# A change to a kernel

A Trainium2 kernel in raw Bass. Each change is traced through the code before it is run; then its result is given, and at the end why.

## The inputs

From the reference program:

~~~python
kernel_name = 'mk_macaron_d1_jaxref_r8_71a774'
~~~

The reference program's inputs, by name, type and shape:

~~~text
L0_attn_x: float32 [2, 2048, 256]
L0_attn_conv_w: float32 [3, 256, 192]
L0_attn_conv_b: float32 [192]
L0_attn_wq: float32 [64, 8, 64]
L0_attn_bq: float32 [8, 64]
L0_attn_wk: float32 [64, 8, 64]
L0_attn_bk: float32 [8, 64]
L0_attn_wv: float32 [64, 8, 64]
L0_attn_bv: float32 [8, 64]
L0_attn_wo: float32 [8, 64, 64]
L0_attn_bo: float32 [64]
L0_attn_proj_w: float32 [64, 256]
L0_attn_proj_b: float32 [256]
L0_ffn_gate_up_proj: float32 [8, 352, 256]
L0_ffn_down_proj: float32 [8, 256, 176]
L0_ffn_router_w: float32 [8, 256]
~~~

## The kernel

This version passes the check below. Parts that the changes do not touch are left out, as marked.

~~~python
from contextlib import ExitStack
import numpy as np
import concourse.bass as bass
from concourse import mybir
ALU = mybir.AluOpType
ACT = mybir.ActivationFunctionType
AX = mybir.AxisListType
F32 = mybir.dt.float32
F32R = mybir.dt.float32r
BF16 = mybir.dt.bfloat16
I32 = mybir.dt.int32
P = 128
BATCH, SEQ, D = 2, 2048, 256
TOKENS = BATCH * SEQ
TILES = TOKENS // P
DC = D // P
E, TOPK = 8, 2
H = 176
GU = 2 * H
HW = H // 2
HC = ((0, HW), (HW, HW))
EW = DC * GU + 2 * D
SLOT_TILES = (TOPK * TOKENS + E * (P - 1)) // P
SLOT_TILES += SLOT_TILES % 2
TAPS, W = 3, 64
NH, KD = 8, 64
SCALE = float(KD) ** -0.5
# ... lines 28 to 33 stand in the diff
BATCHED = 4
EPS = 1e-5
MAGIC = 12582912.0
RSQRT_SEED = float(0x5F3759DF)
MASKED = -1e9
class Overlay:
    def __init__(self, tensor):
        self.tensor, self.at = tensor, 0
    def take(self, rows, n, width):
        first, self.at = self.at, self.at + n * width
        return self.tensor[0:rows, first:self.at].rearrange("p (n w) -> p n w", w=width)
class Steps:
    def __init__(self, eng, sem, gate=None):
        self.eng, self.sem, self.gate, self.n, self.loop = eng, sem, gate, 0, 0
    def did(self, instruction):
        instruction.then_inc(self.sem, 1)
        self.n += 1
    def wait(self):
        self.eng.wait_ge(self.sem, self.loop + self.n)
        if self.gate:
            self.eng.sem_inc(self.gate, 1)
    def enter(self, var, per_round):
        self.n0, self.per_round = self.n, per_round
        self.loop = var * per_round
    def leave(self, rounds):
        assert self.n == self.n0 + self.per_round, (self.n - self.n0, self.per_round)
        self.n, self.loop = self.n0 + rounds * self.per_round, 0
NEWTON = 1 + 3 * 4
def newton(eng, st, va, g, t):
    st.did(eng.tensor_scalar(g.bitcast(I32), va.bitcast(I32), -0.5, RSQRT_SEED, ALU.mult, ALU.add))
    st.wait()
    for _ in range(3):
        st.did(eng.tensor_tensor(t, g, g, ALU.mult))
        st.wait()
        st.did(eng.tensor_tensor(t, t, va, ALU.mult))
        st.wait()
        st.did(eng.tensor_scalar(t, t, -0.5, 1.5, ALU.mult, ALU.add))
        st.wait()
        st.did(eng.tensor_tensor(g, g, t, ALU.mult))
        st.wait()
def macaron_kernel(nc, x, conv_w, conv_b, wq, wk, wvT, wo, bq, bk, bo, proj_w, proj_b, gupT, dpT, rwT,
                   out, h_dram, y_dram):
    ctx = ExitStack()
    with ctx:
        def sb(name, shape, dt=F32):
            return ctx.enter_context(nc.sbuf_tensor(name, shape, dt))
        def pb(name, banks):
            return ctx.enter_context(nc.psum_tensor(name, [P, 512 * banks], F32))
        def sem(name):
            return ctx.enter_context(nc.semaphore(name))
# ... lines 84 to 87 left out
        rw_sb = sb("rw_sb", [P, DC * E])
        conv_sb = sb("conv_sb", [P, DC, TAPS * 3 * W])
        convb_sb = sb("convb_sb", [P, 1])
        wqk_sb = sb("wqk_sb", [P, NH * KD])
        bqk_sb = sb("bqk_sb", [P, 2, NH // 2])
        wvT_sb = sb("wvT_sb", [KD, NH, W + 1])
        wo_sb = sb("wo_sb", [KD, NH, W])
        wvo_hi = sb("wvo_hi", [P, NH * W], F32R)
        wvo_lo = sb("wvo_lo", [P, NH * W], F32R)
# ... lines 97 to 107 stand in the diff
        ident_bf = sb("ident_bf", [P, P], BF16)
        mask_bf = sb("mask_bf", [P, 4 * P], BF16)
        iota_i = sb("iota_i", [P, P], I32)
        iota_f = sb("iota_f", [P, P])
        part_i = sb("part_i", [P, 1], I32)
        part_f = sb("part_f", [P, 1])
        erank = sb("erank", [P, E])
        zeros = sb("zeros", [P, TILES * E])
        keep = sb("keep", [P, TILES])
        stats = sb("stats", [P, GROUP, 6])
        mv = sb("mv", [P, GROUP, 2])
# ... lines 119 to 125 stand in the diff
        lg2 = in_routing.take(P, TILES, E)
        tmp = in_routing.take(P, TILES, E)
        top = sb("top", [P, TOPK, TILES])
        pick = sb("pick", [P, TOPK, TILES])
        oh = sb("oh", [P, TOPK, TILES, E])
        sel_bf = sb("sel_bf", [P, TILES * E], BF16)
        wts = sb("wts", [P, TOPK, TILES])
        wtmp = sb("wtmp", [P, 2, TILES])
        tot = in_routing.take(P, E, TILES)
        cum = in_routing.take(P, E, TILES)
# ... lines 136 to 146 left out
        pr = sb("pr", [P, 2, NH, P])
# ... lines 148 to 152 left out
        RING = 4
        PAIRS = 4
        stage = sb("stage", [P, 2, RING], I32)
        in_experts = Overlay(shared)
        rows = in_experts.take(P, RING, D)
        rowsT_hi = sb("rowsT_hi", [P, 2, D], F32R)
        rowsT_lo = sb("rowsT_lo", [P, 2, D], F32R)
        gate = in_experts.take(P, 2, H)
        hid = in_experts.take(P, 2, H)
        hidT_hi = sb("hidT_hi", [HW, 2, 2 * P], F32R)
        hidT_lo = sb("hidT_lo", [HW, 2, 2 * P], F32R)
        y_sb = in_experts.take(P, RING, D)
        cstage = sb("cstage", [P, 2, PAIRS * TOPK], I32)
        cslots = cstage[:, :, :].rearrange("p a n -> p (a n)").rearrange("p (q k) -> p q k", k=TOPK)
# ... lines 167 to 173 stand in the diff
        qk = sb("qk", [P, 2, P])
# ... lines 175 to 183 stand in the diff
        moments = sb("moments", [P, 2, 2, 2])
        lnvar = sb("lnvar", [P, 2])
        arstd = sb("arstd", [P, 2])
        at = sb("at", [P, 2])
        shift = sb("shift", [P, 2])
# ... lines 189 to 197 stand in the diff
        phase = sem("phase")
# ... lines 199 to 205 stand in the diff
        high = sem("high")
        low = sem("low")
        first = {n: sem(f"first_{n}") for n in "normed transposed copied stored0 stored1".split()}
        last = {n: sem(f"last_{n}") for n in "g0 g1 g2 g3 combined gate".split()}
        x_in = [sem(f"x_in{g}") for g in range(GROUPS)]
        R = [dict() for _ in range(2)]
        for L in range(2):
            for n in ("picked", "diff", "expd", "counted", "tiles", "lanes", "numbered", "tabled", "table",
                      "gate_pool", "staged", "g0", "g1", "g2", "g3", "rowsT", "rowsT_hi", "rowsT_lo", "gu", "silu",
                      "hid", "hidT", "hidT_hi", "hidT_lo",
# ... lines 216 to 224 stand in the diff
        final = sem("final")
        passed_dve = sem("passed_dve")
        passed_pool = sem("passed_pool")
        ENGINES = 5
        block = ctx.enter_context(nc.Block())
        x_rows = x.rearrange("b s d -> (b s) d").rearrange("(i p) d -> p i d", p=P)
        out_rows = out.rearrange("b s d -> (b s) d").rearrange("(i p) d -> p i d", p=P)
        x_view = x_sb[:, :].rearrange("p (i d) -> p i d", d=D)
        w_view = w_lo[:, :].rearrange("p (e n) -> p e n", n=EW)
        loads = [(w_view[:, :, 0:DC * GU], gupT)]
        loads += [(w_view[0:HW, :, DC * GU + c * D:DC * GU + (c + 1) * D], dpT[o:o + w, :, :])
                  for c, (o, w) in enumerate(HC)]
        loads += [(conv_sb[:, :, :], conv_w), (convb_sb[:, 0:1], conv_b[0:2 * W, :]),
# ... lines 238 to 245 stand in the diff
                cols = bass.ds(e * EW + at, width)
                yield w_lo[0:rows_of, cols], w_hi[0:rows_of, cols], w_lo[0:rows_of, cols].bitcast(F32R)
        def x_tile(t):
            return x_sb[:, bass.ds(t * D, D)]
        def after(eng, sem, n):
            if not isinstance(n, int) or n > 0:
                eng.wait_ge(sem, n)
        FIRST_TURN, LOOP_FROM, LOOP_TO, LAST_TURN = -GATHER, 8, TILES - GATHER, TILES + POST
        FIRST_RSTD = 1 - COMBINE
        UNROLL = 4
        def turns(eng, turn, chain=None, per=0):
            for i in range(FIRST_TURN, LOOP_FROM):
                turn(i, i % UNROLL)
            with eng.Fori(0, (LOOP_TO - LOOP_FROM) // UNROLL) as j:
                if chain:
                    chain.enter(j, UNROLL * per)
                for u in range(UNROLL):
                    turn(LOOP_FROM + UNROLL * j + u, u)
            if chain:
                chain.leave((LOOP_TO - LOOP_FROM) // UNROLL)
            for i in range(LOOP_TO, LAST_TURN):
                turn(i, i % UNROLL)
# ... lines 268 to 278 left out
        def there(b):
            return not isinstance(b, int) or 0 <= b < TILES
# ... lines 281 to 286 left out
        def _(sp):
# ... lines 288 to 294 left out
            def store_first():
                with sp.Fori(0, GROUPS // 2) as j:
                    for k in range(2):
                        sp.wait_ge(first["normed"], GROUP * (2 * j + k + 1))
# ... lines 299 to 302 left out
            def store_second():
                with sp.Fori(0, TILES // 2) as j:
                    for q in range(2):
                        sp.wait_ge(T["routed"], 2 * j + q + 1)
                        sp.dma_start(h_dram[bass.ds((2 * j + q) * P, P), :], hr[:, q, :]
                                     ).then_inc(T[f"stored{q}"], 16)
                for q in range(2):
                    sp.wait_ge(T[f"stored{q}"], 16 * TILES // 2)
            def store_y(L):
                r = R[L]
                for u in range(RING):
                    sp.sem_inc(r[f"st{u}"], 16)
# ... lines 315 to 331 left out
            with sp.Fori(0, TILES // 2) as g:
                sp.wait_ge(final, 2 * (g + 1))
                sp.dma_start(out_rows[:, bass.ds(2 * g, 2), :], x_view[:, bass.ds(2 * g, 2), :]).then_inc(written, 16)
            sp.wait_ge(written, 16 * (TILES // 2))
        @block.gpsimd
        def _(pool):
            made_n = [0]
            def const_step(ins):
                ins.then_inc(made, 1)
                made_n[0] += 1
                pool.wait_ge(made, made_n[0])
# ... lines 343 to 348 left out
            const_step(pool.tensor_copy(ident_bf[:, :], ident[:, :]))
            const_step(pool.memset(mask_bf[:, :], 0.0))
            mask_rows = mask_bf[:, :].rearrange("p (h s) -> p h s", s=P)
            const_step(pool.affine_select(out=mask_rows, in_=mask_rows, compare_op=ALU.is_ge, fill=MASKED,
                                          base=0, pattern=[[0, 4], [-1, P]], channel_multiplier=1))
            const_step(pool.iota(iota_i[:, :], pattern=[[1, P]], base=0, channel_multiplier=0))
            const_step(pool.iota(part_i[:, :], pattern=[[0, 1]], base=0, channel_multiplier=1))
            const_step(pool.memset(zeros[:, :], 0.0))
            const_step(pool.memset(keep[:, :], 1.0))
# ... lines 358 to 364 stand in the diff
            def low_parts(first, last):
                with pool.Fori(first, last) as e:
                    for n, (whole, hi, lo) in enumerate(weight_parts(e)):
                        pool.wait_ge(high, 2 * e + n + 1)
                        pool.tensor_tensor(lo, whole, hi.bitcast(F32), ALU.subtract).then_inc(low, 1)
            def numbers(L):
                r = R[L]
                with pool.Fori(0, TILES // BATCHED // 2) as j:
                    for p in range(2):
                        pool.wait_ge(r["tiles"], 2 * j + p + 1)
                        for k in range(TOPK):
                            ins = pool.tensor_tensor(
# ... lines 377 to 380 left out
            def gather_rows(L):
                r = R[L]
                half = 2 * RING
                with pool.Fori(0, SLOT_TILES // half) as j:
                    for k in range(2):
                        pool.wait_ge(r["rowsT"], (2 * j + k) * RING + 1)
                        ids = tok_i[:, bass.ds((2 * j + k) * RING, RING)]
                        pool.tensor_copy(stage[:, k, :], ids).then_inc(r["staged"], 1)
                        pool.wait_ge(r["staged"], 2 * j + k + 1)
                        for u in range(RING):
                            pool.wait_ge(r["rowsT"], (2 * j + k) * RING + u + 1)
                            pool.sem_inc(r["gate_pool"], 1)
# ... lines 393 to 396 left out
            def gather_pairs(L, z):
                r = R[L]
                with pool.Fori(0, TILES // PAIRS // 2) as j:
                    for half in range(2):
                        first_tile = (2 * j + half) * PAIRS
                        pool.wait_ge(z["combined"], first_tile + 1)
                        pool.tensor_copy(cstage[:, half, :], slot_i[:, bass.ds(first_tile, PAIRS), :]
                                         .rearrange("p i k -> p (i k)")).then_inc(r["staged"], 1)
                        pool.wait_ge(r["staged"], SLOT_TILES // RING + 2 * j + half + 1)
                        for p in range(PAIRS):
                            pool.wait_ge(z["combined"], first_tile + p + 1)
                            pool.sem_inc(z["gate"], 1)
                            for k in range(TOPK):
                                pool.indirect_dma_start(
                                    out=yg[:, p, k, :], out_offset=None, in_=y_dram[:, :],
                                    in_offset=bass.IndirectOffsetOnAxis(
                                        ap=cstage[:, half, p * TOPK + k:p * TOPK + k + 1], axis=0)
                                ).then_inc(z[f"g{p}"], 16)
# ... lines 415 to 426 stand in the diff
                        pool.sem_inc(t["gate"], 1)
                        pool.tensor_copy(cslots[:, q, :], slot_i[:, bass.ds(b, 1), :]
                                         .rearrange("p a k -> p (a k)")).then_inc(t["stage"], 1)
                        pool.wait_ge(t["stage"], b + 1)
                        pool.sem_inc(t["gate"], 1)
                        for k in range(TOPK):
                            pool.indirect_dma_start(
# ... lines 434 to 440 stand in the diff
            numbers(0)
            end_phase(pool, 1)
            gather_rows(0)
            end_phase(pool, 2)
            attention()
            end_phase(pool, 3)
# ... lines 447 to 452 left out
        def _(a):
            def experts(r):
                a.sem_inc(r["rowsT_hi"], 2)
                a.sem_inc(r["hidT_hi"], 2)
                a.sem_inc(r["y_sb"], 2)
                def silu_s(p, s):
                    a.wait_ge(r["gu"], s + 1 + 2)
                    a.wait_ge(r["hid"], s + 1)
                    a.activation(gate[:, p, :], CC[:, 512 * p:512 * p + H], ACT.Silu).then_inc(r["silu"], 1)
                def rows_high(p, s):
                    a.wait_ge(r["rowsT"], s + 1 + RING)
                    a.wait_ge(r["gu"], s + 1)
                    a.activation(rowsT_hi[:, p, :], (A, B)[p][:, 0:D], ACT.Copy).then_inc(r["rowsT_hi"], 1)
                def hid_high(p, s):
                    a.wait_ge(r["hidT"], s + 1 + 2)
                    a.wait_ge(r["y"], s + 1)
                    a.activation(hidT_hi[:, p, :], (F, G)[p][0:HW, 0:2 * P], ACT.Copy).then_inc(r["hidT_hi"], 1)
# ... lines 470 to 486 left out
            def attention():
                t = T
                def turn(i, u):
                    if there(i + COMBINE - 1) or there(i - 3):
                        after(a, t["before"], upto(i + COMBINE))
                        after(a, t["after"], upto(i - 2))
                        a.activation(lnvar[:, :], moments[:, (u - 1) % 2, :, 1], ACT.Ln, bias=eps[:, 0:1]
                                     ).then_inc(a_steps.sem, 1)
                        a_steps.n += 1
                        a_steps.wait()
# ... lines 497 to 503 stand in the diff
                        after(a, t["logits"], b)
                        a.activation(hT_sb[:, 0, :], A[:, D:2 * D], ACT.Copy).then_inc(t["hT"], 1)
                    if there(i + 2):
                        a.wait_ge(t["qk"], i + 3)
                        a.activation(vst_hi[:, u % 2, :], B[:, P:2 * P], ACT.Copy).then_inc(t["vhi"], 1)
                    if there(i + 4):
                        b, q = i + 4, u % 2
                        a.wait_ge(t["rstd"], i - FIRST_RSTD + 1)
                        after(a, t["xT"], b - 1)
                        a.activation(ha[:, q, :], x_tile(b), ACT.Identity, bias=shift[:, 0:1], scale=arstd[:, 0:1]
                                     ).then_inc(t["normed"], 1)
                    if there(i - 3):
                        b, q = i - 3, (u - 3) % 2
                        a.wait_ge(t["rstd"], i - FIRST_RSTD + 1)
                        after(a, t["hrT"], b - 1)
                        after(a, t[f"stored{q}"], 8 * (b - q))
                        a.activation(hr[:, q, :], x_tile(b), ACT.Identity, bias=shift[:, 1:2], scale=arstd[:, 1:2]
                                     ).then_inc(t["routed"], 1)
                    if there(i - 1):
                        a.wait_ge(t["prT"], i)
                        for half, done in enumerate(("prT_even", "prT_odd")):
# ... lines 525 to 530 stand in the diff
                        if there(i - 4):
                            a.wait_ge(t["hrT"], i - 3)
                        after(a, t["halo"], b - 1)
                        a.activation(xT[:, q, :, TAPS - 1:], A[:, 0:D].rearrange("p (c n) -> p c n", c=DC),
                                     ACT.Copy).then_inc(t["xT_sb"], 1)
                    if there(i):
                        a.wait_ge(t["max"], i + 1)
# ... lines 538 to 544 stand in the diff
                a.wait_ge(wprep, 2)
                a.activation(wvo_hi[:, :], A[:, :], ACT.Copy).then_inc(wprep, 1)
                a.activation(wvo_sum[:, :], B[0:W + 1, 0:W], ACT.Copy).then_inc(wprep, 1)
                a.preload_act_table_set("natural_log_exp_and_others")
                a_steps = Steps(a, a_chain)
                turns(a, turn, a_steps, 1)
            def first_copies():
                def copy(p, t):
                    a.wait_ge(first["transposed"], t + 1)
                    a.activation(hT_sb[:, p, :], (A, B)[p][:, 0:D], ACT.Copy).then_inc(first["copied"], 1)
# ... lines 555 to 559 left out
                with a.Fori(0, E) as e:
                    for p in range(2):
                        copy(p, TILES - 2 * E + 2 * e + p)
                    for whole, hi, _ in weight_parts(e):
                        a.activation(hi, whole, ACT.Copy).then_inc(high, 1)
# ... lines 565 to 567 left out
            a.sem_inc(first["copied"], 2)
# ... lines 569 to 581 left out
        def _(v):
# ... lines 583 to 587 left out
            v.tensor_scalar(erank[:, :], iota_f[:, 0:E], -float(E), None, ALU.add).then_inc(const, 1)
# ... lines 589 to 592 left out
            def first_norm():
                for g in range(GROUPS):
# ... lines 595 to 597 left out
                    st.wait()
                    v.sem_inc(passed_dve, 1)
                    for u in range(GROUP):
                        st.did(v.bn_aggr(mv[:, u, :], stats[:, u, :]))
                    st.wait()
                    st.did(v.tensor_scalar(var[:, :], mv[:, :, 1], EPS, None, ALU.add))
                    st.wait()
# ... lines 605 to 607 left out
                    for u in range(GROUP):
                        if g >= 2:
                            v.wait_ge(first["transposed"], GROUP * (g - 2) + u + 1)
                        v.tensor_scalar(h_rings[g % 2][:, u, :], x_tile(GROUP * g + u), mv[:, u, 0:1],
                                        rstd[:, u:u + 1], ALU.subtract, ALU.mult).then_inc(first["normed"], 1)
            def add_experts(z, t, q, rows_in):
                v.wait_ge(z[f"g{q}"], rows_in)
                for k in range(TOPK):
                    st.did(v.scalar_tensor_tensor(out=x_tile(t), in0=yg[:, q, k, :], scalar=wts[:, k, bass.ds(t, 1)],
                                                  in1=x_tile(t), op0=ALU.mult, op1=ALU.add))
                    st.wait()
                v.sem_inc(z["combined"], 1)
            def last_sum():
                v.sem_inc(last["combined"], PAIRS)
                with v.Fori(0, TILES // PAIRS) as j:
                    st.enter(j, PAIRS * TOPK)
                    for q in range(PAIRS):
                        add_experts(last, PAIRS * j + q, q, 16 * TOPK * (j + 1))
                        v.sem_inc(final, 1)
                st.leave(TILES // PAIRS)
            def route(L, from_psum):
                r = R[L]
                def step(i):
                    st.did(i)
                    st.wait()
# ... lines 633 to 648 left out
                v.tensor_tensor(sel_bf[:, :].rearrange("p (i e) -> p i e", e=E), oh[:, 0, :, :], oh[:, 1, :, :],
                                ALU.add).then_inc(r["picked"], 1)
                v.tensor_tensor(wtmp[:, 1, :], top[:, 1, :], top[:, 0, :], ALU.subtract).then_inc(r["diff"], 1)
# ... lines 652 to 679 left out
                with v.Fori(0, TILES // BATCHED // 2) as j:
                    for p in range(2):
                        v.wait_ge(r["tabled"], 2 * j + p + 1)
                        at = bass.ds((2 * j + p) * BATCHED, BATCHED)
                        for where, onehot, width, done in ((stile, tile_oh, SLOT_TILES, "tiles"),
                                                           (slane, lane_oh, P, "lanes")):
                            for k in range(TOPK):
                                ins = v.tensor_tensor(
# ... lines 688 to 703 left out
            def experts(r):
                v.sem_inc(r["hid"], 2)
                v.sem_inc(r["rowsT_lo"], 2)
                v.sem_inc(r["hidT_lo"], 2)
# ... lines 708 to 712 left out
                def rows_low(p, s):
                    v.wait_ge(r["rowsT_hi"], s + 1 + 2)
                    v.tensor_tensor(rowsT_lo[:, p, :], (A, B)[p][:, 0:D], rowsT_hi[:, p, :].bitcast(F32),
                                    ALU.subtract).then_inc(r["rowsT_lo"], 1)
                def hid_low(p, s):
                    v.wait_ge(r["hidT_hi"], s + 1 + 2)
                    v.tensor_tensor(hidT_lo[:, p, :], (F, G)[p][0:HW, 0:2 * P], hidT_hi[:, p, :].bitcast(F32),
                                    ALU.subtract).then_inc(r["hidT_lo"], 1)
# ... lines 721 to 723 left out
                        rows_low((u + 1) % 2, s + 1)
                    if is_tile(s):
                        hid_s(u % 2, s)
                    if is_tile(s - 1):
                        hid_low((u - 1) % 2, s - 1)
                expert_steps(v, step)
# ... lines 730 to 739 stand in the diff
                        st.did(v.bn_stats(astats[:, 0, :], x_tile(b)))
                        st.wait()
                        v.sem_inc(passed_dve, 1)
                        v.bn_aggr(moments[:, u % 2, 0, :], astats[:, 0, :]).then_inc(t["before"], 1)
                    if there(i + 2):
                        v.wait_ge(t["conv"], i + 3)
                        v.tensor_scalar(qk[:, u % 2, :], B[:, 0:P], convb_sb[:, 0:1], None, ALU.add
                                        ).then_inc(t["qk"], 1)
# ... lines 748 to 767 stand in the diff
                                        negate=True).then_inc(t["max"], 1)
# ... lines 769 to 775 stand in the diff
                        st.wait()
# ... lines 777 to 790 stand in the diff
                        v.tensor_copy(lg[:, bass.ds(b, 1), :].rearrange("p a e -> p (a e)"), B[:, LG_AT:LG_AT + E]
                                      ).then_inc(t["lg"], 1)
                    if there(i + 1):
                        v.wait_ge(t["qkh"], i + 2)
# ... lines 795 to 817 stand in the diff
            route(0, True)
            end_phase(v, 1)
            experts(R[0])
            end_phase(v, 2)
            attention()
            end_phase(v, 3)
# ... lines 824 to 829 left out
        def _(pe):
            held_regs = [pe.alloc_register(f"weights_held{u}") for u in range(2)]
            next_regs = [pe.alloc_register(f"weights_next{u}") for u in range(RING)]
            def weights_vo():
                for h in range(NH):
                    for half in range(2):
                        i = pe.matmul(A[W * half:W * (half + 1), h * W:(h + 1) * W], wvT_sb[:, h, 0:W], wo_sb[:, h, :],
                                      start=True, stop=True)
                i.then_inc(wprep, 1)
                for h in range(NH):
                    i = pe.matmul(B[0:W + 1, 0:W], wvT_sb[:, h, :], wo_sb[:, h, :], start=(h == 0), stop=(h == NH - 1))
                i.then_inc(wprep, 1)
# ... lines 842 to 848 stand in the diff
                def turn(u, t):
                    pe.wait_ge(z["normed"], t + 1)
                    pe.wait_ge(z["copied"], t + 1)
                    for c in range(DC):
                        i = pe.transpose((A, B)[u % 2][:, c * P:(c + 1) * P],
                                         h_rings[u // GROUP][:, u % GROUP, c * P:(c + 1) * P], ident[:, :])
                    i.then_inc(z["transposed"], 1)
                def logits(p, t):
                    pe.wait_ge(z["copied"], t + 3)
                    for c in range(DC):
# ... lines 859 to 869 left out
            def route(L):
# ... lines 871 to 873 left out
                pe.matmul(B[:, 0:TILES * E], ones_bf[:, :], sel_bf[:, :], start=True, stop=True).then_inc(r["counted"], 1)
                pe.matmul(G[:, 0:SLOT_TILES], zeros[:, 0:P], zeros[:, 0:SLOT_TILES], start=True, stop=False,
                          skip_group_check=True)
                pe.sem_inc(r["tabled"], 2)
# ... lines 878 to 886 left out
                pe.matmul(G[:, 0:SLOT_TILES], zeros[:, 0:P], zeros[:, 0:SLOT_TILES], start=False, stop=True,
                          skip_group_check=True).then_inc(r["table"], 1)
            def experts(r):
                pe.sem_inc(r["rowsT"], RING)
                pe.sem_inc(r["gu"], 2)
                pe.sem_inc(r["hidT"], 2)
                pe.sem_inc(r["y"], 2)
# ... lines 894 to 904 left out
                def gate_up(u, s, e):
# ... lines 906 to 908 left out
                    for c in range(DC):
                        at = bass.ds(e + c * GU, GU)
# ... lines 911 to 923 left out
                def down(u, s, e):
# ... lines 925 to 927 left out
                    at = [bass.ds(e + DC * GU + c * D, D) for c in range(2)]
# ... lines 929 to 949 left out
                at = [held(reg) for reg in held_regs]
                for s in range(2):
                    step(s, s, 0, at[s], None)
                with pe.Fori(0, ROUNDS) as j:
                    at = [held(reg) for reg in held_regs + next_regs]
# ... lines 955 to 960 left out
                at = [held(reg) for reg in held_regs + next_regs]
# ... lines 962 to 964 left out
            def attention():
                t = T
                def turn(i, u):
                    if there(i + 2):
                        b, q = i + 2, u % 2
                        pe.wait_ge(t["xT_sb"], b + 1)
# ... lines 971 to 973 left out
                        pe.sem_inc(passed_pe, 1)
                        for k in range(TAPS):
                            for c in range(DC):
                                pe.matmul(B[W * c:W * (c + 1), P:2 * P], conv_sb[:, c, V_AT + k * W:V_AT + (k + 1) * W],
                                          xT[:, q, c, k:k + P], start=(k == 0), stop=(k == TAPS - 1),
                                          skip_group_check=True)
                        for c in range(DC):
                            for k in range(TAPS):
                                x = pe.matmul(B[:, 0:P], conv_sb[:, c, k * P:(k + 1) * P], xT[:, q, c, k:k + P],
                                              start=(c == 0 and k == 0), stop=(c == DC - 1 and k == TAPS - 1))
                        x.then_inc(t["conv"], 1)
                    if there(i):
                        pe.wait_ge(t["qkh_sb"], i + 1)
                        after(pe, t["exp"], i)
                        for half in range(2):
                            pe.matmul(SS[:, 512 * half:512 * (half + 1)], ident_bf[:, :], mask_bf[:, :],
                                      start=True, stop=False, skip_group_check=True)
                        for h in range(NH):
                            lo, at_h, m = KD * (h % 2), HEAD_AT[h], h // 2
# ... lines 993 to 1000 stand in the diff
                    if there(i + 3):
                        b, q = i + 3, (u + 3) % 2
                        pe.wait_ge(t["normed"], b + 1)
                        after(pe, t["xT_sb"], b)
                        after(pe, t["hT"], i - POST + 1)
                        for c in range(DC):
                            x = pe.transpose(A[:, c * P:(c + 1) * P], ha[:, q, c * P:(c + 1) * P], ident[:, :])
                        x.then_inc(t["xT"], 1)
                    if there(i - 4):
                        b, q = i - 4, u % 2
                        pe.wait_ge(t["routed"], b + 1)
                        after(pe, t["hT"], b)
                        if not there(i + 3):
                            pe.wait_ge(t["xT_sb"], TILES)
                        for c in range(DC):
                            x = pe.transpose(A[:, D + c * P:D + (c + 1) * P], hr[:, q, c * P:(c + 1) * P],
# ... lines 1017 to 1027 stand in the diff
                            pe.wait_ge(t["qkv"], i + 3)
                        after(pe, t["lg"], i - POST)
                        for c in range(DC):
                            x = pe.matmul(B[:, LG_AT:LG_AT + E], hT_sb[:, 0, c * P:(c + 1) * P],
                                          rw_sb[:, c * E:(c + 1) * E], start=(c == 0), stop=(c == DC - 1))
                        x.then_inc(t["logits"], 1)
                    if there(i - 1):
                        pe.wait_ge(t["vo_sb"], i + 1 if there(i) else i)
# ... lines 1036 to 1048 stand in the diff
                        pe.sem_inc(passed_pe, 1)
                        for m in range(4):
                            for n in range(2):
                                x = pe.matmul(CC[:, 512 * n + m * P:512 * n + (m + 1) * P],
# ... lines 1053 to 1059 stand in the diff
                        x.then_inc(t["vo"], 1)
                turns(pe, turn)
            pe.wait_ge(rw_in, 16)
            pe.wait_ge(const, 4)
            first_router()
            pe.wait_ge(loaded, 16 * len(loads))
            end_phase(pe, 0)
# ... lines 1067 to 1115 left out
~~~

## The check

Each version is built for the chip and then run in the instruction-level simulator with its race detector on. The run must end, and the outputs must be finite and agree with the reference within bounds. A version can fail by a data race, a semaphore race, a deadlock, NaN or inf, wrong values, a read of memory that it has not written, or a refusal by the build. The simulator fills memory that was never written with NaN and refuses most reads of bytes that still belong to an earlier tile.

## Change 1, to the kernel above

~~~diff
--- before.py
+++ after.py
@@ -28,6 +28,7 @@
 LG_AT = 3 * P
 V_AT = TAPS * 2 * W
 GATHER, COMBINE, POST = 8, 5, 5
+HEAD_STRIDE = 74
 HEAD_AT = [4 * (h % 2) + h // 2 for h in range(NH)]
 GROUP = 8
 GROUPS = TILES // GROUP
@@ -97,11 +98,8 @@
         bo_sb = sb("bo_sb", [W, 1])
         cbv_sb = sb("cbv_sb", [W + 1, 1])
         wvo_sum = sb("wvo_sum", [W + 1, W])
-        mha_bias = sb("mha_bias", [P, 1])
-        proj_sb = sb("proj_sb", [P, D])
-        projb_sb = sb("projb_sb", [33, D])
-        projb_parts = sb("projb_parts", [33, D], F32R)
-        ones_r = sb("ones_r", [33, P], F32R)
+        mha_bias = sb("mha_bias", [W, 1])
+        proj_sb = sb("proj_sb", [W + 1, D])
         ident = sb("ident", [P, P])
         before_bf = sb("before_bf", [P, P], BF16)
         ones_bf = sb("ones_bf", [P, P], BF16)
@@ -119,7 +117,7 @@
         var = sb("var", [P, GROUP])
         rstd = sb("rstd", [P, GROUP])
         nt = sb("nt", [P, GROUP])
-        shared = sb("shared", [P, 3584])
+        shared = sb("shared", [P, 3600])
         hT_sb = sb("hT_sb", [P, 2, D])
         lg = sb("lg", [P, TILES, E])
         in_routing = Overlay(shared)
@@ -167,7 +165,7 @@
         yg = sb("yg", [P, PAIRS, TOPK, D])
         in_attention = Overlay(shared)
         qkh = in_attention.take(P, NH, P)
-        vo = in_attention.take(P, 2, 512)
+        vo = in_attention.take(P, 2, NH * (W + 1)).rearrange("p q (h w) -> p q h w", w=W + 1)
         prT = in_attention.take(P, NH, P)
         ha = in_attention.take(P, 2, D)
         xT = sb("xT", [P, 2, DC, P + TAPS - 1])
@@ -175,9 +173,10 @@
         vst_hi = sb("vst_hi", [P, 2, P], F32R)
         vst_lo = sb("vst_lo", [P, 2, P], F32R)
         nmax = sb("nmax", [P, 2, NH])
-        psums = sb("psums", [P, 2, NH])
-        prec = sb("prec", [P, 2, NH])
-        mhaT = sb("mhaT", [P, P])
+        prec = sb("prec", [P, NH])
+        heads = sb("heads", [P, NH, W])
+        mha = sb("mha", [P, W])
+        mhaT = sb("mhaT", [W + 1, P])
         hr = sb("hr", [P, 2, D])
         eps = sb("eps", [P, 1])
         astats = sb("astats", [P, 2, 6])
@@ -189,9 +188,11 @@
         A = pb("A", 1)
         B = pb("B", 1)
         CC = pb("CC", 2)
-        F = pb("F", 1)
         SS = pb("SS", 2)
-        G = pb("G", 1)
+        FG = pb("FG", 2)
+        F, G = FG[:, 0:512], FG[:, 512:1024]
+        by_head = FG[:, 0:NH * HEAD_STRIDE].rearrange("p (h w) -> p h w", w=HEAD_STRIDE)
+        mha_ps, out_ps = FG[0:W, 640:768], FG[:, 768:1024]
         loaded = sem("loaded")
         made = sem("made")
         const = sem("const")
@@ -199,7 +200,6 @@
         dve = sem("dve")
         pool_steps = sem("pool_steps")
         wprep = sem("wprep")
-        projb = sem("projb")
         qk_scaled = sem("qk_scaled")
         a_chain = sem("a_chain")
         passed_pe = sem("passed_pe")
@@ -216,9 +216,9 @@
                       "y", "y_sb", "st0", "st1", "st2", "st3"):
                 R[L][n] = sem(f"r{L}_{n}")
         T = {n: sem(f"a_{n}") for n in (
-            "g0", "g1", "g2", "g3", "stage", "gate", "combined", "before", "after", "seed", "rstd", "normed", "xT",
-            "xT_sb", "halo", "conv", "qk", "vhi", "qkv", "qkh", "qkh_sb", "vo", "vo_sb", "scores", "max", "exp", "rec",
-            "norm", "prT", "prT_even", "prT_odd", "mha", "mhaT", "out", "res", "routed", "hrT", "hT", "logits", "lg",
+            "g0", "g1", "g2", "g3", "stage", "gate", "combined", "before", "after", "seed", "vo_ones", "rstd", "normed", "xT",
+            "xT_sb", "halo", "conv", "qk", "vhi", "qkv", "qkh", "qkh_sb", "vo", "vo_sb", "scores", "max", "exp",
+            "prT", "prT_even", "prT_odd", "ctx", "heads", "mha", "mha_ps", "mhaT", "out", "res", "routed", "hrT", "hT", "logits", "lg",
             "stored0", "stored1")}
         written = sem("written")
         rw_in = sem("rw_in")
@@ -238,8 +238,7 @@
                   (cbv_sb[0:W, :], conv_b[2 * W:3 * W, :]), (wqk_sb[0:W, :], wq), (wqk_sb[W:2 * W, :], wk),
                   (bqk_sb[:, 0, :], bq.rearrange("a (m p) -> p (a m)", p=P)),
                   (bqk_sb[:, 1, :], bk.rearrange("a (m p) -> p (a m)", p=P)), (wvT_sb[:, :, :], wvT),
-                  (wo_sb[:, :, :], wo), (bo_sb[:, :], bo), (proj_sb[0:W, :], proj_w), (proj_sb[W:2 * W, :], proj_w),
-                  (projb_sb[0:1, :], proj_b), (projb_sb[32:33, :], proj_b)]
+                  (wo_sb[:, :, :], wo), (bo_sb[:, :], bo), (proj_sb[0:W, :], proj_w), (proj_sb[W:W + 1, :], proj_b)]
         N_CONST = 11 + BATCH + 3
         def weight_parts(e):
             for rows_of, at, width in ((P, 0, DC * GU), (HW, DC * GU, 2 * D)):
@@ -358,7 +357,7 @@
             for b in range(1, BATCH + 1):
                 edge = b * TILES // BATCH - 1
                 const_step(pool.memset(keep[:, edge:edge + 1], 0.0))
-            const_step(pool.memset(mha_bias[:, :], 0.0))
+            const_step(pool.memset(mhaT[W:W + 1, :], 1.0))
             const_step(pool.memset(cbv_sb[W:W + 1, :], 1.0))
             const_step(pool.memset(eps[:, :], EPS))
             assert made_n[0] == N_CONST
@@ -415,12 +414,29 @@
             def attention():
                 t = T
                 def turn(i, u):
-                    if there(i - 1):
-                        q = (u - 1) % 2
-                        pool.wait_ge(t["rec"], i)
-                        pool.tensor_tensor(pr[:, q, :, :], pr[:, q, :, :],
-                                           prec[:, q, :].unsqueeze(2).to_broadcast([P, NH, P]),
-                                           ALU.mult).then_inc(t["norm"], 1)
+                    if there(i + COMBINE - 1) or there(i - 3):
+                        m = moments[:, (u - 1) % 2, :, :]
+                        pool.wait_ge(t["seed"], i - FIRST_RSTD + 1)
+                        pool.sem_inc(passed_pool, 1)
+                        steps.did(pool.tensor_scalar(at[:, :], m[:, :, 1], EPS, -0.5, ALU.add, ALU.mult))
+                        for other in (arstd, arstd):
+                            steps.wait()
+                            steps.did(pool.tensor_tensor(at[:, :], at[:, :], other[:, :], ALU.mult))
+                        steps.wait()
+                        steps.did(pool.tensor_scalar(at[:, :], at[:, :], 1.5, None, ALU.add))
+                        steps.wait()
+                        steps.did(pool.tensor_tensor(arstd[:, :], arstd[:, :], at[:, :], ALU.mult))
+                        steps.did(pool.tensor_scalar(shift[:, :], m[:, :, 0], -1.0, None, ALU.mult))
+                        steps.wait()
+                        pool.tensor_tensor(shift[:, :], shift[:, :], arstd[:, :], ALU.mult).then_inc(t["rstd"], 1)
+                    if there(i + 3):
+                        b, q = i + 3, (u + 3) % 2
+                        pool.wait_ge(t["xT_sb"], b + 1)
+                        after(pool, t["conv"], b)
+                        pool.sem_inc(passed_pool, 1)
+                        pool.tensor_tensor(xT[:, 1 - q, :, 0:TAPS - 1], xT[:, q, :, P:P + TAPS - 1],
+                                           keep[:, bass.ds(b, 1)].unsqueeze(2).to_broadcast([P, DC, TAPS - 1]),
+                                           ALU.mult).then_inc(t["halo"], 1)
                     b, q = i + GATHER, (u + GATHER) % PAIRS
                     if there(b):
                         after(pool, t["combined"], b - PAIRS + 1)
@@ -434,7 +450,9 @@
                                 out=yg[:, q, k, :], out_offset=None, in_=y_dram[:, :],
                                 in_offset=bass.IndirectOffsetOnAxis(ap=cslots[:, q, k:k + 1], axis=0)
                             ).then_inc(t[f"g{q}"], 16)
-                turns(pool, turn)
+                steps = Steps(pool, pool_steps, passed_pool)
+                pool.memset(vo[:, :, :, W:W + 1], 1.0).then_inc(t["vo_ones"], 1)
+                turns(pool, turn, steps, 6)
             low_parts(0, E - 3)
             end_phase(pool, 0)
             low_parts(E - 3, E)
@@ -497,7 +515,8 @@
                         a.activation(arstd[:, :], lnvar[:, :], ACT.Exp, scale=-0.5).then_inc(t["seed"], 1)
                     if there(i):
                         a.wait_ge(t["vo"], i + 1)
-                        a.activation(vo[:, u % 2, :], F[:, :], ACT.Copy).then_inc(t["vo_sb"], 1)
+                        a.activation(vo[:, u % 2, :, 0:W], F.rearrange("p (h w) -> p h w", w=W), ACT.Copy
+                                     ).then_inc(t["vo_sb"], 1)
                     if there(i - POST):
                         b = i - POST
                         a.wait_ge(t["hrT"], b + 1)
@@ -525,6 +544,10 @@
                             a.activation(prT[:, 4 * half:4 * half + 4, :],
                                          CC[:, 512 * half:512 * (half + 1)].rearrange("p (h n) -> p h n", h=4),
                                          ACT.Copy).then_inc(t[done], 1)
+                    if there(i - 2):
+                        a.wait_ge(t["mha_ps"], i - 1)
+                        after(a, t["out"], i - 2)
+                        a.activation(mhaT[0:W, :], mha_ps, ACT.Identity, bias=mha_bias[:, 0:1]).then_inc(t["mhaT"], 1)
                     if there(i + 3):
                         b, q = i + 3, (u + 3) % 2
                         a.wait_ge(t["xT"], b + 1)
@@ -538,7 +561,7 @@
                         after(a, t["prT"], i - 1)
                         for h in range(NH):
                             e = a.activation(pr[:, u % 2, h, :], SS[:, h * P:(h + 1) * P], ACT.Exp,
-                                             bias=nmax[:, u % 2, h:h + 1], accum_out=psums[:, u % 2, h:h + 1])
+                                             bias=nmax[:, u % 2, h:h + 1])
                         e.then_inc(t["exp"], 1)
                 a.activation(wqk_sb[0:W, :], wqk_sb[0:W, :], ACT.Copy, scale=SCALE).then_inc(qk_scaled, 1)
                 a.activation(bqk_sb[:, 0, :], bqk_sb[:, 0, :], ACT.Copy, scale=SCALE).then_inc(qk_scaled, 1)
@@ -730,10 +753,6 @@
             def attention():
                 t = T
                 def turn(i, u):
-                    if there(i - 1):
-                        q = (u - 1) % 2
-                        v.wait_ge(t["exp"], i)
-                        v.reciprocal(prec[:, q, :], psums[:, q, :]).then_inc(t["rec"], 1)
                     if there(i + COMBINE):
                         b, q = i + COMBINE, (u + COMBINE) % PAIRS
                         add_experts(t, b, q, 16 * TOPK // PAIRS * (b - q + PAIRS))
@@ -748,20 +767,6 @@
                         v.wait_ge(t["vhi"], i + 3)
                         v.tensor_tensor(vst_lo[:, u % 2, :], B[:, P:2 * P], vst_hi[:, u % 2, :].bitcast(F32),
                                         ALU.subtract).then_inc(t["qkv"], 1)
-                    if there(i + COMBINE - 1) or there(i - 3):
-                        m = moments[:, (u - 1) % 2, :, :]
-                        v.wait_ge(t["seed"], i - FIRST_RSTD + 1)
-                        st.did(v.scalar_tensor_tensor(out=at[:, :], in0=arstd[:, :], scalar=-0.5, in1=arstd[:, :],
-                                                      op0=ALU.mult, op1=ALU.mult))
-                        st.wait()
-                        st.did(v.scalar_tensor_tensor(out=at[:, :], in0=m[:, :, 1], scalar=EPS, in1=at[:, :],
-                                                      op0=ALU.add, op1=ALU.mult))
-                        st.wait()
-                        st.did(v.scalar_tensor_tensor(out=arstd[:, :], in0=at[:, :], scalar=1.5, in1=arstd[:, :],
-                                                      op0=ALU.add, op1=ALU.mult))
-                        st.wait()
-                        v.scalar_tensor_tensor(out=shift[:, :], in0=m[:, :, 0], scalar=-1.0, in1=arstd[:, :],
-                                               op0=ALU.mult, op1=ALU.mult).then_inc(t["rstd"], 1)
                     if there(i):
                         v.wait_ge(t["scores"], i + 1)
                         v.tensor_reduce(nmax[:, u % 2, :], SS[:, :].rearrange("p (h s) -> p h s", s=P), AX.X, ALU.max,
@@ -769,7 +774,7 @@
                     if there(i - 2):
                         b = i - 2
                         v.wait_ge(t["out"], b + 1)
-                        st.did(v.tensor_tensor(x_tile(b), x_tile(b), G[:, 0:D], ALU.add))
+                        st.did(v.tensor_tensor(x_tile(b), x_tile(b), out_ps, ALU.add))
                         st.wait()
                         v.sem_inc(t["res"], 1)
                         st.did(v.bn_stats(astats[:, 1, :], x_tile(b)))
@@ -777,14 +782,12 @@
                         v.sem_inc(passed_dve, 1)
                         v.bn_aggr(moments[:, u % 2, 1, :], astats[:, 1, :]).then_inc(t["after"], 1)
                     if there(i - 1):
-                        v.wait_ge(t["mha"], i)
-                        v.tensor_scalar(mhaT[:, :], F[:, 0:P], mha_bias[:, 0:1], None, ALU.add).then_inc(t["mhaT"], 1)
-                    if there(i + 3):
-                        b, q = i + 3, (u + 3) % 2
-                        v.wait_ge(t["xT_sb"], b + 1)
-                        after(v, t["conv"], b)
-                        v.tensor_scalar(xT[:, 1 - q, :, 0:TAPS - 1], xT[:, q, :, P:P + TAPS - 1],
-                                        keep[:, bass.ds(b, 1)], None, ALU.mult).then_inc(t["halo"], 1)
+                        v.wait_ge(t["ctx"], i)
+                        st.did(v.reciprocal(prec[:, :], by_head[:, :, W]))
+                        st.wait()
+                        v.tensor_tensor(heads[:, :, :], by_head[:, :, 0:W],
+                                        prec[:, :].unsqueeze(2).to_broadcast([P, NH, W]), ALU.mult
+                                        ).then_inc(t["heads"], 1)
                     if there(i - POST):
                         b = i - POST
                         v.wait_ge(t["logits"], b + 1)
@@ -795,23 +798,20 @@
                         v.tensor_tensor(qkh[:, :, :], CC[:, :].rearrange("p (m n) -> p m n", n=P),
                                         bqk_sb[:, :, :].rearrange("p a m -> p (a m)").unsqueeze(2)
                                         .to_broadcast([P, NH, P]), ALU.add).then_inc(t["qkh_sb"], 1)
-                v.tensor_copy(ones_r[:, :], ones_bf[0:33, :]).then_inc(projb, 1)
-                st.did(v.tensor_copy(projb_parts[:, :], zeros[0:33, 0:D]))
-                st.wait()
-                v.tensor_copy(projb_parts[0:1, :], projb_sb[0:1, :]).then_inc(projb, 1)
-                st.did(v.tensor_copy(projb_parts[32:33, :], projb_sb[32:33, :]))
-                st.wait()
-                v.tensor_tensor(projb_parts[32:33, :], projb_sb[32:33, :], projb_parts[32:33, :].bitcast(F32),
-                                ALU.subtract).then_inc(projb, 1)
+                    if there(i - 1):
+                        v.wait_ge(t["heads"], i)
+                        after(v, t["mha_ps"], i - 1)
+                        v.tensor_reduce(mha[:, :], heads[:, :, :].rearrange("p h w -> p w h"), AX.X, ALU.add
+                                        ).then_inc(t["mha"], 1)
                 st.did(v.memset(moments[:, :, :, :], 1.0))
                 v.memset(xT[:, 0, :, 0:TAPS - 1], 0.0).then_inc(const, 1)
                 v.wait_ge(wprep, 4)
                 v.tensor_tensor(wvo_lo[:, :], A[:, :], wvo_hi[:, :].bitcast(F32), ALU.subtract).then_inc(wprep, 1)
                 v.wait_ge(wprep, 6)
-                v.tensor_tensor(mha_bias[0:W, :], G[0:W, 0:1], bo_sb[:, :], ALU.add).then_inc(wprep, 1)
+                v.tensor_tensor(mha_bias[:, :], G[0:W, 0:1], bo_sb[:, :], ALU.add).then_inc(wprep, 1)
                 v.wait_ge(wprep, 7)
                 v.wait_ge(qk_scaled, 2)
-                turns(v, turn, st, TOPK + 1 + 3 + 2)
+                turns(v, turn, st, TOPK + 1 + 2 + 1)
             first_norm()
             end_phase(v, 0)
             v.wait_ge(loaded, 16 * len(loads))
@@ -842,7 +842,7 @@
                 pe.wait_ge(wprep, 4)
                 pe.matmul(G[0:W, 0:1], wvo_sum[:, :], cbv_sb[:, :], start=True, stop=True).then_inc(wprep, 1)
                 pe.wait_ge(wprep, 7)
-                pe.wait_ge(projb, 3)
+                pe.wait_ge(T["vo_ones"], 1)
                 pe.wait_ge(qk_scaled, 2)
             def first_router():
                 z = first
@@ -993,8 +993,12 @@
                             x = pe.matmul(SS[:, at_h * P:(at_h + 1) * P], qkh[lo:lo + KD, m, :],
                                           qkh[lo:lo + KD, 4 + m, :], start=False, stop=True, skip_group_check=True)
                         x.then_inc(t["scores"], 1)
+                    if there(i - 2):
+                        after(pe, t["res"], i - 2)
+                        pe.wait_ge(t["mha"], i - 1)
+                        pe.transpose(mha_ps, mha[:, :], ident[:, :]).then_inc(t["mha_ps"], 1)
                     if there(i - 1):
-                        pe.wait_ge(t["norm"], i)
+                        pe.wait_ge(t["exp"], i)
                         for h in range(NH):
                             x = pe.transpose(CC[:, h * P:(h + 1) * P], pr[:, (u - 1) % 2, h, :], ident[:, :])
                         x.then_inc(t["prT"], 1)
@@ -1017,11 +1021,8 @@
                                              ident[:, :])
                         x.then_inc(t["hrT"], 1)
                     if there(i - 2):
-                        after(pe, t["res"], i - 2)
                         pe.wait_ge(t["mhaT"], i - 1)
-                        pe.matmul(G[:, 0:D], mhaT[:, :], proj_sb[:, :], start=True, stop=False)
-                        pe.matmul(G[:, 0:D], ones_r[:, :], projb_parts[:, :], start=False, stop=True
-                                  ).then_inc(t["out"], 1)
+                        pe.matmul(out_ps, mhaT[:, :], proj_sb[:, :], start=True, stop=True).then_inc(t["out"], 1)
                     if there(i - POST):
                         pe.wait_ge(t["hT"], i - POST + 1)
                         if there(i + 2):
@@ -1036,13 +1037,12 @@
                         pe.wait_ge(t["prT_even"], i)
                         pe.wait_ge(t["prT_odd"], i)
                         pe.sem_inc(passed_pe, 1)
-                        for m in range(NH // 2):
-                            for half in range(2):
-                                h = 2 * m + half
-                                x = pe.matmul(F[W * half:W * (half + 1), 0:P],
-                                              vo[:, (u - 1) % 2, h * W:(h + 1) * W], prT[:, HEAD_AT[h], :],
-                                              start=(m == 0), stop=(m == NH // 2 - 1), skip_group_check=True)
-                        x.then_inc(t["mha"], 1)
+                        for h in range(NH):
+                            if h == NH - 1:
+                                after(pe, t["res"], i - 1)
+                            x = pe.matmul(by_head[:, h, 0:W + 1], prT[:, HEAD_AT[h], :], vo[:, (u - 1) % 2, h, :],
+                                          start=True, stop=True)
+                        x.then_inc(t["ctx"], 1)
                     if there(i + 1):
                         b, q = i + 1, (u + 1) % 2
                         pe.wait_ge(t["qkv"], b + 1)
@@ -1053,7 +1053,7 @@
                                               wqk_sb[W * n:W * (n + 1), m * P:(m + 1) * P], qk[W * n:W * (n + 1), q, :],
                                               start=True, stop=True)
                         x.then_inc(t["qkh"], 1)
-                        after(pe, t["mhaT"], i)
+                        after(pe, t["heads"], i)
                         after(pe, t["vo_sb"], i + 1)
                         for n, (part, weights) in enumerate(((vst_hi, wvo_hi), (vst_hi, wvo_lo), (vst_lo, wvo_hi))):
                             x = pe.matmul(F[:, :], part[:, q, :], weights[:, :], start=(n == 0), stop=(n == 2))
~~~

### Trace

**Step 1. The hunks, in order.**
- Constants: `HEAD_STRIDE = 74` is added.
- SBUF: `mha_bias` becomes [W,1] and `proj_sb` [W+1,D]. The `projb` tensors and `ones_r` go.
- `shared` grows to 3600 columns. `vo` becomes [P,2,NH,W+1].
- `psums` goes. `prec` is single-buffered, `heads` and `mha` are new, and `mhaT` is [W+1,P].
- PSUM: `F` and `G` become halves of `FG`, which also carries the views `by_head`, `mha_ps` and `out_ps`.
- Semaphores: `projb`, `rec` and `norm` go. `vo_ones`, `ctx`, `heads` and `mha_ps` come.
- Loads: `proj_b` goes to row 64 of `proj_sb`.
- Pool constants: the memset of row 64 of `mhaT` replaces that of `mha_bias`.
- Pool attention: the normalisation of `pr` goes. The rstd refinement and the halo copy arrive from Vector, and the `vo` ones memset is added.
- Scalar: `vo` copy by head, the `mhaT` copy, and Exp without an accumulator.
- Vector: rstd, halo and `rec` leave. `heads` and `mha` arrive. The per-turn count becomes 6.
- PE: `mha_ps` transpose, prT waits `exp`, one projection matmul, `ctx` per head, and the vo matmul waits `heads`.

**Step 2. Spaces and banks.** `shared` takes 1024 + 2·520 + 1024 + 512 = 3600, exactly its width. The other SBUF changes mostly shrink it. PSUM stays at A1 + B1 + CC2 + SS2 + FG2 = 8 banks. Head 6 occupies 444..508, inside bank F. Head 7 starts at 518 and ends at 582, inside bank G. `mha_ps` is 640..767 and `out_ps` 768..1023, both in G. No matmul output crosses a bank. Each head has one matmul with `start=True`, so clearing the bits of neighbouring heads loses no accumulation.

**Step 3. Do two engines meet in bank G?** PE writes `mha_ps` after `mha`, and Scalar reads it after `mha_ps`. PE writes `out_ps` only after `pe.wait_ge(t["mhaT"], i - 1)`. Vector reads it after `out`, and head 7 is written after `after(pe, t["res"], i - 1)`. Vector reads `by_head` after `ctx`. PE next writes F after `after(pe, t["heads"], i)`, and the next G write waits `mha`, which follows `heads`. These are ordered.

**Step 4. New names and their first writers.** `mhaT[W:W+1]` is set by Pool in the constants, and rows 0..63 by Scalar before `mhaT`. The ones in `vo[..., W]` are set by Pool after phase 2 and waited on by PE through `T["vo_ones"]`. Scalar writes only `0:W`, so the bytes are disjoint. The softmax sum therefore comes out in column 64 of each head, and `by_head[:, :, W]` reads it. The per-head division followed by a sum over heads equals the old normalised sum, and bias and projection follow.

**Step 5. Do the new waits close a cycle?** Turn i, middle: PE scores(i) needs `qkh_sb` from Vector turn i-1. `mha_ps`(i-2) needs `mha` from the end of Vector turn i-1. Scalar's `mhaT` in turn i needs that transpose. PE out(i-2) needs `mhaT`, Vector res(i-2) needs `out`, and PE head 7 of tile i-1 needs `res` ≥ i-1, which is that same res. Vector heads(i-1) then needs `ctx`. `mha`(i-1) needs `mha_ps` ≥ i-1, already issued in PE turn i. No cycle appears.

**Step 6. Counts.** Pool does six `did` per turn: one tensor_scalar, two multiplies, an add, a multiply and the shift scale, matching `turns(pool, turn, steps, 6)`. Vector does 2 in `add_experts`, 1 bn_stats, 2 in res and 1 reciprocal, which makes 6 = TOPK+1+2+1. Whether the left-out Pool lines use `pool_steps` earlier is not visible. The refinement algebra, arstd·(1.5 − 0.5(var+eps)·arstd²), is unchanged.

**Step 7. What went with the block removed from Vector?** The old block held `v.wait_ge(t["seed"], i - FIRST_RSTD + 1)`. It made Vector wait until Scalar's Ln had read `moments`, and Vector itself then read `moments` in its own queue. Now Scalar and Pool are the readers. The question is what keeps Vector's next `bn_aggr` into the same half behind them.

Middle turn, i = 12: Pool and Scalar read half (u-1)%2 = 1, and Vector next writes half 1 in turn 13. Before that, Vector turn 12 waits `out` and `ctx`. `ctx` depends on `prT_even`, which Scalar issues after its `normed`, and that waits `rstd` of turn 12. The strict FIFO of Scalar, as the Trainium skill's PSUM page states for that engine, carries this order. The steady state closes.

**Step 8. The first trips.** `FIRST_RSTD` = -4, and u = i % 4.
- Vector turn -5: tile 0, u = 3, writes `moments[:, 1, 0, :]`, so `before` = 1.
- Scalar turn -4: u = 0, Ln reads `moments[:, 1, :, 1]`, then Exp increments `seed` to 1.
- Pool turn -4: waits `seed` ≥ 1, then reads `m = moments[:, 1]`, its variance in the first step and its mean in the sixth.
- Vector turn -4: tile 1, writes half 0.
- Vector turn -3: tile 2, u = 1, writes `moments[:, 1, 0, :]` again.

What does Vector wait on between turns -5 and -3? `if there(i + 2)` is false until i = -2. `there(i)`, `there(i-1)`, `there(i-2)`, `there(i-POST)` and `there(i+1)` are all false. Only `add_experts` remains, with `v.wait_ge(z[f"g{q}"], rows_in)`: for tile 2 that is g2 ≥ 8·(2−2+4) = 32, plus its own `st.wait()`.

**Step 9. Could g2 imply that Pool has passed turn -4?** Tile 2 is gathered at i + GATHER = 2, so in Pool turn -6, two turns before the read. Pool turn -4 gathers tile 4, which Vector needs only in turn -1. `combined` runs from Vector to Pool, the wrong direction. `passed_dve` and `before` are increments by Vector, not waits. No edge leads from Pool's turn -4 read, nor from Scalar's Ln, to Vector's turn -3 `bn_aggr`. The same holds one turn later: Pool turn -3 reads half 0, and Vector turn -2 writes half 0 before its `conv` wait.

So the write to `moments[:, 1, 0, :]` for tile 2 is unordered with reads on two other engines. Reading tile 2's statistics for tile 0 would also give wrong values, but only on some schedules.

**Step 10. Remaining moved reads.** Pool's halo waits `xT_sb` b+1 and `conv` b, as Vector's did, and Scalar waits `halo` b-1 before rewriting that half. Pool rewrites `shift` and `arstd` only after the next `seed`, which Scalar issues behind its own `normed` and `routed` reads. `heads` and `prec` are rewritten after `ctx`, which comes after PE's wait on `mha`. `pr` is rewritten after `prT`. These hold.

**Step 11. Forecast.** The missing edge on `moments` in turns -4 to -2 is present on every schedule and arises before any attention output. The expected first failure is a data race between Vector's `bn_aggr` and the `moments` reads of Scalar and Pool. Nothing else printed points to an earlier refusal or hang.

Verdict before the run: it fails with a data race (chance of passing: 7 in 100).

### Result

The version failed with a data race.

~~~text
RaceCondition: Single-core race (core 0)
WRITE(moments) without proper synchronization with prior op READ(moments) which is Pool instruction #157, but this WRITE is only synchronized with Pool instructions through #151.
Prior Instruction I-571 :  PL TensorScalarPtr out=[dt.float32@at_set:[[2, 128], [1, 2]]] in=[dt.float32@moments_set+5:[[8, 128], [2, 2]], 0.00001, -0.5] op0=AluOpType.add reverse0=False op1=AluOpType.mult reverse1=False apply_transpose=False is_tensor_scalar_addr=False is_scalar_tensor_tensor=False is_tensor_tensor_scan=False negate_second_output=False  update:S[pool_steps]++1
Current Instruction I-3434 : DVE BNStatsAggregate out=[dt.float32@moments_set+4:[[8, 128], [1, 2]]] in=[dt.float32@astats_set:[[12, 128], [1, 6]]]  update:S[a_before]++1
~~~

## Trying a fix

Step 9 found it. `moments_set+5` is the half-1 variance that Pool #157 reads while updating `pool_steps`; DVE I-3434 overwrites that half (`+4`, `a_before`), ordered only through Pool #151. A repair must make Vector's turn i wait for `rstd` of turn i-1, hence `i - FIRST_RSTD`.

~~~diff
--- before.py
+++ after.py
@@ -760,4 +760,5 @@
                         st.wait()
                         v.sem_inc(passed_dve, 1)
+                        after(v, t["rstd"], i - FIRST_RSTD)
                         v.bn_aggr(moments[:, u % 2, 0, :], astats[:, 0, :]).then_inc(t["before"], 1)
                     if there(i + 2):
~~~

In turn -3 the wait asks for 1, the increment of Pool's turn -4. It follows Pool's waits on both `moments` reads, and `seed` brings Scalar's Ln with it. Turns -5 and -4 ask for nothing. Pool's turn i-1 needs no Vector work of turn i, so no cycle is expected. The next `rstd` increment follows Scalar's wait on the previous one. The main risk is a fault hidden elsewhere in the large change. Chance of passing: 77 in 100.

The patched version passed the check.

The run confirms that the one added wait is enough and that no cycle closes. It does not test the left-out lines one by one, and the patched version was not run on a chip. The patch cures the fault and keeps the whole change. The only overlap it gives up is in the prologue, up to turn 1, where Vector's `before` aggregation can no longer run ahead of Pool's refinement of the previous turn. The wait need not be on `rstd`: any edge that follows the reads of `moments` on Scalar and Pool would do, and `rstd` is an existing semaphore that follows both. No other place needs mending.

## Why change 1 failed

The deciding rule is that a write to a double buffer needs an edge from every reader of the half it reuses. Before the change Vector was itself a reader: its `v.wait_ge(t["seed"], i - FIRST_RSTD + 1)` covered Scalar's Ln, and its `st.wait()` after the next `bn_stats` covered its own reads. The Trainium skill's overview calls unsynchronised access by two engines a real hazard, so the results on a chip could be wrong too (not run).

The trace in hindsight. The forecast was right, by the true cause. Step 8 decided it, by running turns -5 to -3 by hand, and step 9 closed off the gather as an ordering; both hold.

The span in step 11 is incomplete. By the printed waits, Vector's `before` writes in turns -1, 0 and 1 are also unordered with Pool's reads one turn earlier. From turn 2 the `ctx` path of step 7 orders them. The patched line covers all of these turns.

The `after` write needs no such line: `out` follows Scalar's `mhaT` copy, which stands behind that turn's `rstd` wait in Scalar's queue.

Step 6 left earlier uses of `pool_steps` open, and the failing run did not reach a verdict on the later steps. The patched version keeps those lines and passed in the simulator.

To carry over. When a block that reads a double buffer moves to another engine, check what makes the buffer's writer wait for the new reader, and run the prologue turns by hand, because a path through later pipeline stages may not exist there yet.
